# A change to a kernel

A Trainium2 kernel in raw Bass. Each change is traced through the code before it is run; then its result is given, and at the end why.

## The inputs

The reference program's inputs, by name, type and shape:

~~~text
L0_attn_x: float32 [2, 2048, 128]
L0_attn_Wq: float32 [8, 128, 128]
L0_attn_bq: float32 [8, 128]
L0_attn_Wk: float32 [8, 128, 128]
L0_attn_bk: float32 [8, 128]
L0_attn_Wv: float32 [8, 128, 128]
L0_attn_bv: float32 [8, 128]
L0_attn_Wo: float32 [8, 128, 128]
L0_attn_bo: float32 [8, 128]
L0_attn_ln1_s: float32 [8, 128]
L0_attn_ln1_b: float32 [8, 128]
L0_attn_Wf1: float32 [8, 128, 512]
L0_attn_bf1: float32 [8, 512]
L0_attn_Wf2: float32 [8, 512, 128]
L0_attn_bf2: float32 [8, 128]
L0_attn_ln2_s: float32 [8, 128]
L0_attn_ln2_b: float32 [8, 128]
L0_ffn_Wr: float32 [128, 8]
L0_ffn_W1: float32 [8, 128, 512]
L0_ffn_b1: float32 [8, 512]
L0_ffn_W2: float32 [8, 512, 128]
L0_ffn_b2: float32 [8, 128]
~~~

## The kernel

This version passes the check below. Parts that the changes do not touch are left out, as marked.

~~~python
import concourse.bass as bass
from concourse import mybir
from contextlib import ExitStack
L, D, F, E = 8, 128, 512, 8
T, P = 4096, 128
SEQ_TILES = 4
TS = 512
TILES = T // TS
STEPS = L * TILES
TT = T // P
MT = TT + E - 1
MTP = MT + 1
FC = F // P
EPS_LN, EPS_IN, EPS_Z = 1e-6, 1e-5, 1e-6
CQ, CK, CV, CF1 = 0, D, 2 * D, 3 * D
SCOLS = 3 * D + F
CO, CF2, CP = 0, D, D + F
BQ, BK, BV, BO, S1C, B1C, BF2, S2C, B2C, BF1 = range(10)
WCOLS = CP + 9 + FC
PAIRS = MTP // 2
MCOLS = 2 * F + FC
def build(nc, x, spack, wpack, wr, mpack, b2, out):
    f32, f32r, bf16, i32, u32 = mybir.dt.float32, mybir.dt.float32r, mybir.dt.bfloat16, mybir.dt.int32, mybir.dt.uint32
    ALU, ACT, AX = mybir.AluOpType, mybir.ActivationFunctionType, mybir.AxisListType
    ctx = ExitStack()
    with ctx:
        def sb(name, shape, dt=f32):
            return ctx.enter_context(nc.sbuf_tensor(name, shape, dt))
        def sem(name):
            return ctx.enter_context(nc.semaphore(name))
        xs = nc.dram_tensor("moe_in", (MTP * P, D), f32, kind="Internal").ap()
        ys = nc.dram_tensor("moe_out", (MTP * P, D), f32, kind="Internal").ap()
# ... lines 33 to 44 left out
        qz = sb("qz", [P, TILES, TS])
        mq = sb("mq", [P, 4, TS])
        kvz = sb("kvz", [P, 8, TS])
        kz, vz = kvz[:, 0:4, :], kvz[:, 4:8, :]
# ... lines 49 to 63 left out
        kvp = sb("kvp", [P, TILES])
        ks = sb("ks", [P, 2, 6])
        nwo = sb("nwo", [P, 2, D])
        bo2 = sb("bo2", [P, 2])
# ... lines 68 to 101 left out
        my = sb("my", [P, 2, D])
        res = qz[:, 0:4, :].rearrange("p g (a d) -> p g a d", d=D)
        zero = nil[:, 0:TS]
        B = [ctx.enter_context(nc.psum_tensor(f"bank{i}", [P, TS], f32)) for i in range(8)]
        QKV, OB, O2, TOK, HB = B[0:2], B[2], B[3], B[4:6], B[6:8]
        in_x, in_w, in_r = [sem(f"in_x{i}") for i in range(4)], [sem(f"in_w{i}") for i in range(2)], sem("in_r")
        in_s, wh_d, wl_d, xh_d, xl_d, x1h_d, x1l_d = (sem(n) for n in ("in_s", "wh_d", "wl_d", "xh_d", "xl_d", "x1h_d", "x1l_d"))
        consts = sem("consts")
        st0_d, ag0_d, ve0_d, rs0_d, xn_d = sem("st0_d"), sem("ag0_d"), sem("ve0_d"), sem("rs0_d"), sem("xn_d")
        xn_T, xT_d, logits_d, rchain, rexp = sem("xn_T"), sem("xT_d"), sem("logits_d"), sem("rchain"), sem("rexp")
        rdiff, onehot_d, counts_d, slots_d, expid_d = sem("rdiff"), sem("onehot_d"), sem("counts_d"), sem("slots_d"), sem("expid_d")
        zeroed, scattered, gathered = sem("zeroed"), [sem(f"scattered{i}") for i in range(2)], sem("gathered")
        m_w = [sem(f"m_w{i}") for i in range(2)]
        m_T, m_xT, m_f1, m_h, m_f2, m_y, m_st = sem("m_T"), sem("m_xT"), sem("m_f1"), sem("m_h"), sem("m_f2"), sem("m_y"), sem("m_st")
        qkv_mm, qkv_ev, min_d, exp_k, exp_q = (sem(n) for n in ("qkv_mm", "qkv_ev", "min_d", "exp_k", "exp_q"))
        K_d, KV_d, Q_d, cchain, coef_d, nwo_d, bo_mm, bo_d = (sem(n) for n in
            ("K_d", "KV_d", "Q_d", "cchain", "coef_d", "nwo_d", "bo_mm", "bo_d"))
        ln_d, s_d, eq_d = sem("ln_d"), sem("s_d"), sem("eq_d")
        o_mm, o_gelu, h_mm, h_gelu, f2_mm, f2_gelu = (sem(n) for n in ("o_mm", "o_gelu", "h_mm", "h_gelu", "f2_mm", "f2_gelu"))
        y_d, tok_d, bn_d, ag_d, ve_d, rs_d, nrm_d, feat_d, xo_d = ([sem(f"{n}{i}") for i in (1, 2)] for n in
            ("y_d", "tok_d", "bn_d", "ag_d", "ve_d", "rs_d", "nrm_d", "feat_d", "xo_d"))
        fin_T, fin_r1, fin_r2, fin_st = sem("fin_T"), sem("fin_r1"), sem("fin_r2"), [sem(f"fin_st{i}") for i in range(4)]
        block = ctx.enter_context(nc.Block())
        LOOP = range(2, 50)
        PSTEPS = (2, 4, 6, 8, 12, 14)
        PTURN = len(PSTEPS)
        def steps(eng, step, first=-6):
            for j in range(first, LOOP.start):
                step(j, lambda k: 0)
            with eng.Fori(0, len(LOOP) // 16, 1) as turn:
                scaled = {k: eng.snap(turn * int(16 * k)) for k in (0.125, 0.25, PTURN / 16, 1, 1.25, 2, 3, 4, 6, 18)}
                n = scaled.get
                for j in range(LOOP.start, LOOP.start + 16):
                    step(j, n)
            for j in range(LOOP.stop, STEPS + 2):
                step(j, lambda k: 0)
        def ok(i):
            return 0 <= i < STEPS
        def pair(j):
            if j < LOOP.start:
                return None
            if j < LOOP.stop:
                k = (j - LOOP.start) % 16
                return PTURN * ((j - LOOP.start) // 16) + PSTEPS.index(k) if k in PSTEPS else None
            p = PTURN * (len(LOOP) // 16) + (j - LOOP.stop) // 2
            return p if j % 2 == 0 and p < PAIRS else None
        def by_vector(j):
            return j % 2 == 1 or pair(j) is not None
        def bank(a, c):
            return QKV[(3 * a + c) % 2][:, :]
        def tile_of(i):
            return slice(i % TILES * TS, (i % TILES + 1) * TS)
        def lay(i):
            return i // TILES % 2
        def vec(i, c):
            return w[:, lay(i), CP + c:CP + c + 1]
        def seq(i):
            return i // SEQ_TILES % 2
        def nseq(i, n):
            return n(0.25) + i // SEQ_TILES + 1
        def wait_input(eng, a, n):
            if a >= TILES:
                eng.wait_ge(xo_d[1], n(1) + a - TILES + 1)
            else:
                eng.wait_ge(xT_d, a + 1)
            if a >= 1:
                eng.wait_ge(qkv_mm, n(3) + 3 * a)
        def finished(j):
            return {61: (0, 1), 62: (2,), 63: (3, 4), 64: (5,), 65: (6,)}.get(j, ())
        @block.sync
        def _(eng):
# ... lines 173 to 183 left out
            def split_weights(m):
                eng.wait_ge(wl_d, m)
                eng.dma_start(wst[:, :], spack[bass.ds(m, 1), :, :].rearrange("l p c -> p (l c)")).then_inc(in_s, 16)
            def load_experts(row):
                for i in range(2):
                    ex = eng.value_load(exi[0:1, bass.ds(row + i, 1)], min_val=0, max_val=E - 1)
                    eng.dma_start(wm[:, i, :], mpack[bass.ds(ex, 1), :, :].rearrange("e p c -> p (e c)")).then_inc(m_w[i], 16)
                    eng.dma_start(b2r[0:1, i, :], b2[bass.ds(ex, 1), :]).then_inc(m_w[i], 16)
                    eng.dma_start(mx[:, i, :], xs[bass.ds((row + i) * P, P), :]).then_inc(m_w[i], 16)
            def step(j, n):
                if j == 1:
                    eng.wait_ge(expid_d, 1)
                    for half in scattered:
                        eng.wait_ge(half, 16 * TT // 2)
                    load_experts(0)
                if j % TILES == TILES - 1 and 0 < (j + 9) // TILES < L:
                    split_weights(n(0.125) + (j + 9) // TILES)
                if (j + 7) % TILES == 0 and (j + 7) // TILES < L:
                    m = (j + 7) // TILES
                    if m >= 2:
                        eng.wait_ge(xo_d[1], n(1) + j - 1)
                        eng.dma_start(w[:, m % 2, :], wpack[bass.ds(n(0.125) + m, 1), :, :].rearrange("l p c -> p (l c)")).then_inc(in_w[m % 2], 16)
                p = pair(j)
                if p is not None:
                    eng.wait_ge(m_f2, n(PTURN / 16) + p + 1)
                    if p + 1 < PAIRS:
                        load_experts(n(PTURN / 16) * 2 + 2 * (p + 1))
                    eng.wait_ge(m_y, n(PTURN / 16) + p + 1)
                    eng.dma_start(ys[bass.ds((n(PTURN / 16) + p) * (2 * P), 2 * P), :].rearrange("(i p) d -> p i d", i=2), my[:, :, :]).then_inc(m_st, 16)
# ... lines 213 to 220 left out
        def _(eng):
# ... lines 222 to 228 left out
            eng.memset(ones_r[:, :], 1.0).then_inc(consts, 1)
            eng.iota(w8[:, :], [[-1, E]], base=E, channel_multiplier=0, allow_small_or_imprecise_dtypes=True).then_inc(consts, 1)
            eng.iota(tix[:, :], [[1, MTP]], base=0, channel_multiplier=0, allow_small_or_imprecise_dtypes=True).then_inc(consts, 1)
            eng.wait_ge(consts, 10)
            eng.affine_select(out=ident[:, :], in_=ident[:, :], compare_op=ALU.not_equal, fill=1.0,
# ... lines 234 to 236 left out
            def split_weights(a, n):
                eng.wait_ge(in_s, n(2) + 2 * a + 16)
                eng.tensor_tensor(out=wh[:, lay(a), :], in0=wst[:, :], in1=nil[:, :], op=ALU.add).then_inc(wh_d, 1)
                eng.wait_ge(wh_d, n(0.125) + a // TILES + 1)
                eng.tensor_tensor(out=wl[:, lay(a), :], in0=wst[:, :], in1=wh[:, lay(a), :].bitcast(f32), op=ALU.subtract).then_inc(wl_d, 1)
            for c in range(4):
                part = slice(8 * c, 8 * c + 8)
                eng.wait_ge(ag0_d, c + 1)
                eng.tensor_scalar(rs0[:, 0, part], ag0[:, part, 1], EPS_IN, 1.0, ALU.add, ALU.mult).then_inc(ve0_d, 1)
                eng.wait_ge(ve0_d, c + 1)
                eng.tensor_tensor(out=rs0[:, 1, part], in0=rs0[:, 0, part], in1=mhalf[:, part], op=ALU.pow).then_inc(rs0_d, 1)
            split_weights(0, lambda k: 0)
            SCATTER = {-3: (4,), -2: (5, 6), -1: (7, 0), 0: (1, 2), 1: (3,)}
            def scatter(first):
                for t in range(first, first + 4):
                    eng.indirect_dma_start(xs, bass.IndirectOffsetOnAxis(ap=slot[:, t:t + 1], axis=0),
                                           xn[:, t, :], None).then_inc(scattered[t // (TT // 2)], 16)
            def norm_root(g, i, n):
                eng.wait_ge(ag_d[i], n(1) + g + 1)
                eng.tensor_tensor(out=ve[:, i, :], in0=ag[:, i, :, 1], in1=epst[:, :], op=ALU.add).then_inc(ve_d[i], 1)
                eng.wait_ge(ve_d[i], n(1) + g + 1)
                eng.tensor_tensor(out=rstd[:, i, :], in0=ve[:, i, :], in1=mhalf[:, 0:4], op=ALU.pow).then_inc(rs_d[i], 1)
            def gather(j, part):
                if not 57 <= j < 61:
                    return
                if part[0] == 0:
                    eng.wait_ge(m_st, 16 * PAIRS)
                    eng.wait_ge(KV_d, j + 4)
                groups = (*range(4 * (j - 57), 4 * (j - 56)), *range(4 * (j - 53), 4 * (j - 52)))
                for t in (groups[i] for i in part):
                    eng.indirect_dma_start(xg[:, t, :], None, ys,
                                           bass.IndirectOffsetOnAxis(ap=slot[:, t:t + 1], axis=0)).then_inc(gathered, 16)
            def step(j, n):
                a = j + 6
                if ok(j - 2):
                    norm_root(j - 2, 1, n)
                if ok(j):
                    norm_root(j, 0, n)
                if j == -3:
                    eng.wait_ge(slots_d, 1)
                    eng.wait_ge(zeroed, 16 * (MTP * D // TS))
                for q in SCATTER.get(j, ())[1:]:
                    scatter(4 * q)
                gather(j, range(6))
                if ok(a):
                    eng.wait_ge(xh_d, n(1) + a + 1)
                    eng.tensor_tensor(out=xl[:, :], in0=xT[:, tile_of(a)], in1=xh[:, :].bitcast(f32), op=ALU.subtract).then_inc(xl_d, 1)
                if ok(j):
                    eng.wait_ge(x1h_d, n(1) + j + 1)
                    eng.tensor_tensor(out=x1l[:, :], in0=x1[:, j % 2, :], in1=x1h[:, :].bitcast(f32), op=ALU.subtract).then_inc(x1l_d, 1)
                for q in SCATTER.get(j, ())[:1]:
                    scatter(4 * q)
                gather(j, range(6, 8))
                if ok(a + 1) and (a + 1) % TILES == 0:
                    split_weights(a + 1, n)
            steps(eng, step)
        @block.scalar
        def _(eng):
# ... lines 295 to 297 left out
            def probabilities():
                eng.wait_ge(rdiff, 1)
                eng.activation(re[:, :, :].rearrange("p t e -> p (t e)"), rd[:, :, :].rearrange("p t e -> p (t e)"), ACT.Exp).then_inc(rexp, 1)
            def expert_gelus(p, n):
                nc.scalar.preload_act_table_set("gelu_and_others")
                for i in range(2):
                    eng.wait_ge(m_f1, n(PTURN / 16) * 2 + 2 * p + i + 1)
                    for f in range(FC):
                        last = eng.activation(mh[:, i, f, :], HB[i][:, f * P:(f + 1) * P], ACT.Gelu,
                                              bias=wm[:, i, 2 * F + f:2 * F + f + 1])
                    last.then_inc(m_h, 1)
                nc.scalar.preload_act_table_set("gelu_apprx_tanh_and_others")
            def step(j, n):
                if ok(j):
                    if j % SEQ_TILES == 0:
                        eng.wait_ge(bo_d, nseq(j, n))
                    eng.wait_ge(o_mm, n(1) + j + 1)
                    eng.activation(OB[:, :], OB[:, :], ACT.Gelu_apprx_tanh, bias=bo2[:, seq(j):seq(j) + 1]).then_inc(o_gelu, 1)
                v = j + 5
                if ok(v):
                    if v >= 4:
                        eng.wait_ge(KV_d, n(1) + v - 3)
                    eng.wait_ge(qkv_mm, n(3) + 3 * v + 3)
                    eng.wait_ge(qkv_ev, n(3) + 3 * v + 2)
                    eng.activation(vz[:, v % 4, :], QKV[(3 * v + 2) % 2][:, :], ACT.Identity, bias=vec(v, BV)).then_inc(qkv_ev, 1)
                if j == 1:
                    eng.wait_ge(scattered[1], 16 * TT // 2)
                if ok(j - 1):
                    for f in range(FC):
                        eng.wait_ge(h_mm, n(4) + 4 * (j - 1) + f + 1)
                        eng.activation(hb[:, f, :], HB[f % 2][:, :], ACT.Gelu_apprx_tanh, bias=vec(j - 1, BF1 + f)).then_inc(h_gelu, 1)
                if ok(j - 2) and j % 2 == 0:
                    eng.wait_ge(feat_d[1], n(1) + j - 1)
                    eng.activation(xT[:, tile_of(j - 2)], OB[:, :], ACT.Identity, scale=vec(j - 2, S2C), bias=vec(j - 2, B2C)).then_inc(xo_d[1], 1)
                if ok(j + 6) and j % 2 == 0:
                    wait_input(eng, j + 6, n)
                    eng.activation(xh[:, :], xT[:, tile_of(j + 6)], ACT.Copy).then_inc(xh_d, 1)
                if j % 2:
                    window(j, n)
                if pair(j) is not None:
                    expert_gelus(pair(j), n)
                if ok(j - 1):
                    eng.wait_ge(f2_mm, n(1) + j)
                    eng.activation(O2[:, :], O2[:, :], ACT.Gelu_apprx_tanh, bias=vec(j - 1, BF2)).then_inc(f2_gelu, 1)
                if ok(j) and not by_vector(j):
                    eng.wait_ge(feat_d[0], n(1) + j + 1)
                    eng.activation(x1[:, j % 2, :], OB[:, :], ACT.Identity, scale=vec(j, S1C), bias=vec(j, B1C)).then_inc(xo_d[0], 1)
                    eng.wait_ge(xo_d[0], n(1) + j + 1)
                    eng.activation(x1h[:, :], x1[:, j % 2, :], ACT.Copy).then_inc(x1h_d, 1)
                a = j + 6
                if ok(a) and not by_vector(j):
                    if a >= 4:
                        eng.wait_ge(KV_d, n(1) + a - 3)
                        eng.wait_ge(Q_d, n(1) + a - 3)
                    for c, (dst, b) in enumerate(((kz[:, a % 4, :], BK), (qz[:, a % TILES, :], BQ))):
                        eng.wait_ge(qkv_mm, n(3) + 3 * a + c + 1)
                        eng.activation(dst, QKV[(3 * a + c) % 2][:, :], ACT.Identity, bias=vec(a, b)).then_inc(qkv_ev, 1)
            def window(j, n):
                ap = [a for a in (j + 4, j + 5) if ok(a)]
                sp = [g for g in (j + 1, j + 2) if ok(g)]
                if ap or sp:
                    nc.scalar.preload_act_table_set("natural_log_exp_and_others")
                if ap:
                    eng.wait_ge(min_d, n(2) + 2 * ap[-1] + 2)
                for a in ap:
                    eng.activation(mk[:, a % 4, :], mk[:, a % 4, :], ACT.Exp).then_inc(exp_k, 1)
                for a in ap:
                    eng.activation(mq[:, a % 4, :], mq[:, a % 4, :], ACT.Exp).then_inc(exp_q, 1)
                if j == -3:
                    probabilities()
                for g in sp:
                    eng.wait_ge(Q_d, n(1) + g + 1)
                    if g % SEQ_TILES == 0:
                        eng.wait_ge(coef_d, nseq(g, n))
                    eng.activation(sz[:, g % 4, :], qz[:, g % TILES, :], ACT.Ln, scale=ks[:, seq(g), 2:3], bias=one[:, 0:1]).then_inc(ln_d, 1)
                for g in sp:
                    eng.wait_ge(ln_d, n(1) + g + 1)
                    eng.activation(sz[:, g % 4, :], sz[:, g % 4, :], ACT.Exp, scale=-1.0).then_inc(s_d, 1)
                if ap or sp:
                    nc.scalar.preload_act_table_set("gelu_apprx_tanh_and_others")
            steps(eng, step)
        @block.vector
        def _(eng):
            def input_moments(c):
                eng.wait_ge(in_x[c], 16)
                for t in range(8 * c, 8 * c + 8):
                    last = eng.bn_stats(st0[:, t, :], x0[:, t, :])
                last.then_inc(st0_d, 1)
                eng.wait_ge(st0_d, c + 1)
                for t in range(8 * c, 8 * c + 8):
                    last = eng.bn_aggr(ag0[:, t, :], st0[:, t, :])
                last.then_inc(ag0_d, 1)
            def input_scale(c):
                eng.wait_ge(rs0_d, c + 1)
                for t in range(8 * c, 8 * c + 8):
                    eng.tensor_scalar(xn[:, t, :], x0[:, t, :], ag0[:, t, 0:1], rs0[:, 1, t:t + 1],
                                      ALU.subtract, ALU.mult).then_inc(xn_d, 1)
# ... lines 395 to 400 left out
            def link(ins):
                chain[0] += 1
                ins.then_inc(rchain, 1)
                eng.wait_ge(rchain, chain[0])
            lg = B[2][:, 0:TT * E].rearrange("p (t e) -> p t e", e=E)
            def choose():
                eng.wait_ge(logits_d, 1)
                link(eng.tensor_reduce(rmx[:, :], lg, AX.X, ALU.max))
                eng.tensor_tensor(out=rd[:, :, :], in0=lg, in1=rmx[:, :].unsqueeze(2).broadcast_to([P, TT, E]), op=ALU.subtract).then_inc(rdiff, 1)
                eng.wait_ge(rdiff, 1)
                link(eng.tensor_scalar(cand[:, :, :], rd[:, :, :], 0.0, None, ALU.is_ge))
                link(eng.tensor_tensor(out=cand[:, :, :], in0=cand[:, :, :], in1=w8[:, :].unsqueeze(1).broadcast_to([P, TT, E]), op=ALU.mult))
                link(eng.tensor_reduce(cmx[:, :], cand[:, :, :], AX.X, ALU.max))
                link(eng.tensor_tensor(out=oh[:, :, :], in0=cand[:, :, :], in1=cmx[:, :].unsqueeze(2).broadcast_to([P, TT, E]), op=ALU.is_equal))
                eng.tensor_copy(ohb[:, :, :], oh[:, :, :]).then_inc(onehot_d, 1)
            def place():
# ... lines 417 to 419 left out
                for e in range(E):
                    last = eng.tensor_tensor_scan(cum[:, :, e], onest[:, :], tot[:, :, e], 0.0, ALU.mult, ALU.add)
                link(last)
                link(eng.tensor_scalar(ntf[:, 0, :], cum[:, TT - 1, :], float(P - 1), None, ALU.add))
                link(eng.tensor_copy(nti[:, 0, :], ntf[:, 0, :]))
                link(eng.tensor_scalar(nti[:, 1, :], nti[:, 0, :], 7, None, ALU.logical_shift_right))
                link(eng.tensor_copy(ntf[:, 1, :], nti[:, 1, :]))
                link(eng.tensor_tensor_scan(ntf[:, 2, :], onest[:, 0:E], ntf[:, 1, :], 0.0, ALU.mult, ALU.add))
                link(eng.tensor_tensor(out=ntf[:, 3, :], in0=ntf[:, 2, :], in1=ntf[:, 1, :], op=ALU.subtract))
                link(eng.tensor_tensor(out=cum[:, :, :], in0=cum[:, :, :], in1=tot[:, :, :], op=ALU.subtract))
                link(eng.tensor_tensor(out=cum[:, :, :], in0=rank, in1=cum[:, :, :], op=ALU.add))
                link(eng.scalar_tensor_tensor(out=cum[:, :, :], in0=ntf[:, 3, :].unsqueeze(1).broadcast_to([P, TT, E]), scalar=float(P),
                                              in1=cum[:, :, :], op0=ALU.mult, op1=ALU.add))
# ... lines 433 to 435 left out
            def experts_of_tiles():
                link(eng.tensor_scalar(exf[:, :], tix[:, :], 0.0, -1.0, ALU.mult, ALU.add))
                for e in range(E):
                    link(eng.scalar_tensor_tensor(out=exf[:, :], in0=tix[:, :], scalar=ntf[0:1, 3, e:e + 1],
                                                  in1=exf[:, :], op0=ALU.is_ge, op1=ALU.add))
                eng.tensor_copy(exi[:, :], exf[:, :]).then_inc(expid_d, 1)
            def probability():
                eng.wait_ge(rexp, 1)
                link(eng.tensor_reduce(psm[:, :], re[:, :, :], AX.X, ALU.add))
                link(eng.reciprocal(pmax[:, :], psm[:, :]))
            def add(g, i, n):
                if i == 0:
                    eng.wait_ge(o_gelu, n(1) + g + 1)
                    eng.tensor_tensor(out=ybuf[:, 0, :], in0=OB[:, :], in1=xT[:, tile_of(g)], op=ALU.add).then_inc(y_d[0], 1)
                else:
                    eng.wait_ge(f2_gelu, n(1) + g + 1)
                    eng.tensor_tensor(out=ybuf[:, 1, :], in0=O2[:, :], in1=x1[:, g % 2, :], op=ALU.add).then_inc(y_d[1], 1)
            def statistics(g, i, n):
                eng.wait_ge(tok_d[i], n(1) + g + 1)
                for c in range(4):
                    last = eng.bn_stats(st[:, i, c, :], TOK[i][:, c * P:(c + 1) * P])
                last.then_inc(bn_d[i], 1)
            def moments(g, i, n):
                eng.wait_ge(in_x[0], 16)
                eng.wait_ge(bn_d[i], n(1) + g + 1)
                for c in range(4):
                    last = eng.bn_aggr(ag[:, i, c, :], st[:, i, c, :])
                last.then_inc(ag_d[i], 1)
            def scale(g, i, n):
                eng.wait_ge(rs_d[i], n(1) + g + 1)
                for c in range(4):
                    last = eng.tensor_scalar(nbuf[:, i, c * P:(c + 1) * P], TOK[i][:, c * P:(c + 1) * P], ag[:, i, c, 0:1],
                                             rstd[:, i, c:c + 1], ALU.subtract, ALU.mult)
                last.then_inc(nrm_d[i], 1)
            def negatives(a, n):
                eng.wait_ge(qkv_ev, n(3) + 3 * a + 1)
                eng.tensor_scalar(mk[:, a % 4, :], kz[:, a % 4, :], 0.0, None, ALU.min).then_inc(min_d, 1)
                eng.wait_ge(qkv_ev, n(3) + 3 * a + 2)
                eng.tensor_scalar(mq[:, a % 4, :], qz[:, a % TILES, :], 0.0, None, ALU.min).then_inc(min_d, 1)
            def sum_k(a, n):
                eng.wait_ge(exp_k, n(1) + a + 1)
                eng.scalar_tensor_tensor(out=mk[:, a % 4, :], in0=kz[:, a % 4, :], scalar=1.0, in1=mk[:, a % 4, :],
                                         op0=ALU.add, op1=ALU.max, accum_out=kp[:, a % TILES:a % TILES + 1]).then_inc(K_d, 1)
            def sum_kv(a, n):
                eng.wait_ge(K_d, n(1) + a + 1)
                eng.wait_ge(qkv_ev, n(3) + 3 * a + 3)
                eng.scalar_tensor_tensor(out=vz[:, a % 4, :], in0=vz[:, a % 4, :], scalar=1.0, in1=mk[:, a % 4, :],
                                         op0=ALU.mult, op1=ALU.mult, accum_out=kvp[:, a % TILES:a % TILES + 1]).then_inc(KV_d, 1)
            def queries(a, n):
                eng.wait_ge(exp_q, n(1) + a + 1)
                eng.tensor_scalar(mq[:, a % 4, :], mq[:, a % 4, :], -1.0, 1.0, ALU.add, ALU.add).then_inc(eq_d, 1)
                eng.wait_ge(eq_d, n(1) + a + 1)
                eng.scalar_tensor_tensor(out=qz[:, a % TILES, :], in0=qz[:, a % TILES, :], scalar=1.0, in1=mq[:, a % 4, :],
                                         op0=ALU.add, op1=ALU.max).then_inc(Q_d, 1)
            def nth(a, k, n):
                return n(1.25) + 5 * (a // SEQ_TILES) + k
            def whole_sum_k(a, n):
                s, first = seq(a), a % TILES - 3
                eng.wait_ge(K_d, n(1) + a + 1)
                eng.tensor_reduce(ks[:, s, 0:1], kp[:, first:first + 4], AX.X, ALU.add).then_inc(cchain, 1)
                eng.wait_ge(cchain, nth(a, 1, n))
                eng.tensor_scalar(ks[:, s, 2:3], ks[:, s, 0:1], 1.0 / EPS_Z, None, ALU.mult).then_inc(coef_d, 1)
            def alpha(a, n):
                s, first = seq(a), a % TILES - 3
                eng.tensor_scalar(ks[:, s, 3:4], ks[:, s, 0:1], 1e-30, None, ALU.max).then_inc(cchain, 1)
                eng.wait_ge(cchain, nth(a, 2, n))
                eng.reciprocal(ks[:, s, 4:5], ks[:, s, 3:4]).then_inc(cchain, 1)
                eng.wait_ge(KV_d, n(1) + a + 1)
                eng.tensor_reduce(ks[:, s, 1:2], kvp[:, first:first + 4], AX.X, ALU.add).then_inc(cchain, 1)
                eng.wait_ge(cchain, nth(a, 4, n))
                eng.tensor_tensor(out=ks[:, s, 5:6], in0=ks[:, s, 1:2], in1=ks[:, s, 4:5], op=ALU.mult).then_inc(cchain, 1)
                eng.wait_ge(cchain, nth(a, 5, n))
                eng.tensor_scalar(nwo[:, s, :], w[:, lay(a), CO:CO + D], ks[:, s, 5:6], -1.0, ALU.mult, ALU.mult).then_inc(nwo_d, 1)
            def finish(g):
                if g == 0:
                    eng.wait_ge(gathered, 16 * TT)
                eng.wait_ge(fin_T, 4 * (g + 1))
                if g >= 4:
                    eng.wait_ge(fin_st[g % 4], 16)
                eng.tensor_tensor(out=res[:, g % 4, :, :], in0=QKV[g % 2][:, :].rearrange("p (a d) -> p a d", a=4),
                                  in1=x0[:, 4 * g:4 * g + 4, :], op=ALU.add).then_inc(fin_r1, 1)
                eng.wait_ge(fin_r1, g + 1)
                for c in range(4):
                    t = 4 * g + c
                    eng.scalar_tensor_tensor(out=res[:, g % 4, c, :], in0=xg[:, t, :], scalar=pmax[:, t:t + 1],
                                             in1=res[:, g % 4, c, :], op0=ALU.mult, op1=ALU.add).then_inc(fin_r2, 1)
            def step(j, n):
                a, p, g, b = j + 6, pair(j), j + 1, j + 4
                if ok(j) and j % SEQ_TILES == 0:
                    eng.wait_ge(bo_mm, nseq(j, n))
                    eng.tensor_scalar(bo2[:, seq(j):seq(j) + 1], TOK[0][:, 0:1], vec(j, BO), None, ALU.add).then_inc(bo_d, 1)
                if ok(j):
                    add(j, 0, n)
                if ok(j - 2):
                    statistics(j - 2, 1, n)
                if ok(j - 2):
                    moments(j - 2, 1, n)
                if ok(j):
                    statistics(j, 0, n)
                    moments(j, 0, n)
                if pair(j - 1) is not None:
                    d = pair(j - 1)
                    eng.wait_ge(m_f2, n(PTURN / 16) + d + 1)
                    if d >= 1:
                        eng.wait_ge(m_st, n(6) + 16 * d)
                    eng.tensor_copy(my[:, :, :], QKV[a % 2][:, 0:2 * D].rearrange("p (i d) -> p i d", i=2)).then_inc(m_y, 1)
                if ok(j - 2):
                    scale(j - 2, 1, n)
                if p is not None:
                    eng.wait_ge(m_T, n(PTURN / 16) + p + 1)
                    eng.tensor_copy(mxT[:, :, :], QKV[a % 2][:, 0:2 * P].rearrange("p (i t) -> p i t", i=2)).then_inc(m_xT, 1)
                if ok(b) and b % SEQ_TILES == 3:
                    sum_k(b, n)
                    whole_sum_k(b, n)
                if j % 2:
                    if ok(j - 2):
                        eng.wait_ge(feat_d[1], n(1) + j - 1)
                        eng.tensor_scalar(xT[:, tile_of(j - 2)], OB[:, :], vec(j - 2, S2C), vec(j - 2, B2C), ALU.mult, ALU.add).then_inc(xo_d[1], 1)
                    if ok(a):
                        wait_input(eng, a, n)
                        eng.tensor_copy(xh[:, :], xT[:, tile_of(a)]).then_inc(xh_d, 1)
                if ok(j):
                    scale(j, 0, n)
                if ok(b) and j % 2:
                    if b % SEQ_TILES == 3:
                        sum_kv(b, n)
                    else:
                        sum_k(b, n)
                if j % 2 == 0:
                    if ok(b):
                        sum_k(b, n)
                        sum_kv(b, n)
                    for i in (b - 1, b):
                        if ok(i):
                            queries(i, n)
                if ok(j) and by_vector(j):
                    eng.wait_ge(feat_d[0], n(1) + j + 1)
                    eng.tensor_scalar(x1[:, j % 2, :], OB[:, :], vec(j, S1C), vec(j, B1C), ALU.mult, ALU.add).then_inc(xo_d[0], 1)
                    eng.wait_ge(xo_d[0], n(1) + j + 1)
                    eng.tensor_copy(x1h[:, :], x1[:, j % 2, :]).then_inc(x1h_d, 1)
                if ok(a) and by_vector(j):
                    if a >= 4:
                        eng.wait_ge(KV_d, n(1) + a - 3)
                    eng.wait_ge(qkv_ev, n(3) + 3 * a)
                    eng.wait_ge(qkv_mm, n(3) + 3 * a + 1)
                    eng.tensor_scalar(kz[:, a % 4, :], bank(a, 0), vec(a, BK), None, ALU.add).then_inc(qkv_ev, 1)
                if ok(b) and b % SEQ_TILES == 3:
                    alpha(b, n)
                if ok(a) and by_vector(j):
                    eng.wait_ge(qkv_mm, n(3) + 3 * a + 2)
                    eng.tensor_scalar(qz[:, a % TILES, :], bank(a, 1), vec(a, BQ), None, ALU.add).then_inc(qkv_ev, 1)
                if ok(b) and j % 2 and b % SEQ_TILES != 3:
                    sum_kv(b, n)
                if ok(a - 1) and j % 2 == 0 and p is None:
                    negatives(a - 1, n)
                if j == -6:
                    choose()
                if j == -4:
                    place()
                if j == -3:
                    probability()
                if j == -2:
                    experts_of_tiles()
                if ok(j - 1):
                    add(j - 1, 1, n)
                if ok(a - 1) and j % 2 == 0 and p is not None:
                    negatives(a - 1, n)
                if ok(a) and j % 2 == 0:
                    negatives(a, n)
                for i in finished(j):
                    finish(i)
            steps(eng, step)
            finish(TILES - 1)
        @block.tensor
        def _(eng):
            def logits(first, last):
                eng.wait_ge(in_r, 16)
                for t in range(first, last):
                    eng.wait_ge(xT_d, t // 4 + 1)
                    product = eng.matmul(B[2][:, t * E:(t + 1) * E], xT[:, t * P:(t + 1) * P], wrs[:, :], start=True, stop=True)
                if last == TT:
                    product.then_inc(logits_d, 1)
            eng.wait_ge(consts, 12)
# ... lines 619 to 627 left out
            def counts():
                eng.wait_ge(onehot_d, 1)
                ohv = ohb[:, :, :].rearrange("p t e -> p (t e)")
                eng.matmul(B[3][:, 0:TT * E], onesb[:, :], ohv, start=True, stop=True)
                eng.matmul(B[4][:, 0:TT * E], tri[:, :], ohv, start=True, stop=True).then_inc(counts_d, 1)
            def W(i, c, width=D):
                return w[:, lay(i), c:c + width]
            def to_tokens(g, i, n):
                eng.wait_ge(y_d[i], n(1) + g + 1)
                if g >= 1:
                    eng.wait_ge(nrm_d[i], n(1) + g)
                for c in range(4):
                    last = eng.transpose(TOK[i][:, c * P:(c + 1) * P], ybuf[:, i, c * P:(c + 1) * P], ident[:, :])
                last.then_inc(tok_d[i], 1)
            def to_features(g, i, n):
                eng.wait_ge(nrm_d[i], n(1) + g + 1)
                if i == 0 and g >= 2:
                    eng.wait_ge(xo_d[1], n(1) + g - 1)
                if i == 1 and g + 2 >= STEPS:
                    eng.wait_ge(xo_d[0], STEPS)
                    eng.wait_ge(xo_d[1], g)
                for c in range(4):
                    last = eng.transpose(OB[:, c * P:(c + 1) * P], nbuf[:, i, c * P:(c + 1) * P], ident[:, :])
                last.then_inc(feat_d[i], 1)
            def of_upper(out, i, c, high):
                eng.matmul(out, wh[:, lay(i), c:c + P], high, start=True, stop=False)
                eng.matmul(out, wl[:, lay(i), c:c + P], high, start=False, stop=False)
            def of_lower(out, i, c, low):
                return eng.matmul(out, wh[:, lay(i), c:c + P], low, start=False, stop=True)
            def expert_rows(p, a, n):
                for i in range(2):
                    eng.wait_ge(m_w[i], n(18) + 48 * p + 48)
                eng.wait_ge(qkv_ev, n(3) + 3 * a - 1)
                for i in range(2):
                    last = eng.transpose(QKV[a % 2][:, i * P:(i + 1) * P], mx[:, i, :], ident[:, :])
                last.then_inc(m_T, 1)
            def expert_up(p, n):
                eng.wait_ge(m_xT, n(PTURN / 16) + p + 1)
                for i in range(2):
                    for f in range(FC):
                        last = eng.matmul(HB[i][:, f * P:(f + 1) * P], wm[:, i, f * P:(f + 1) * P], mxT[:, i, :],
                                          start=True, stop=True)
                    last.then_inc(m_f1, 1)
            def expert_down(p, a, i, n):
                if i == 0:
                    eng.wait_ge(qkv_ev, n(3) + 3 * a + 2)
                for f in range(FC):
                    eng.matmul(QKV[(a + 1) % 2][:, i * D:(i + 1) * D], mh[:, i, f, :], wm[:, i, F + f * D:F + (f + 1) * D],
                               start=(f == 0), stop=False)
                last = eng.matmul(QKV[(a + 1) % 2][:, i * D:(i + 1) * D], ones_r[:, :], b2r[:, i, :], start=False, stop=True)
                if i == 1:
                    last.then_inc(m_f2, 1)
            def project(a, n):
                if a % TILES == 0:
                    eng.wait_ge(in_w[lay(a)], n(1) + a // (2 * TILES) * 16 + 16)
                    eng.wait_ge(wl_d, n(0.125) + a // TILES + 1)
                eng.wait_ge(xh_d, n(1) + a + 1)
                for c in range(2):
                    if 3 * a + c >= 2:
                        eng.wait_ge(qkv_ev, n(3) + 3 * a + c - 1)
                    of_upper(bank(a, c), a, (CK, CQ)[c], xh[:, :])
            def project_lower(a, n):
                eng.wait_ge(xl_d, n(1) + a + 1)
                for c in range(2):
                    of_lower(bank(a, c), a, (CK, CQ)[c], xl[:, :]).then_inc(qkv_mm, 1)
            def project_v(a, n):
                eng.wait_ge(qkv_ev, n(3) + 3 * a + 1)
                of_upper(bank(a, 2), a, CV, xh[:, :])
                of_lower(bank(a, 2), a, CV, xl[:, :]).then_inc(qkv_mm, 1)
            def hidden(g, f, n):
                for c in (f, f + 1):
                    if 4 * g + c >= 2:
                        eng.wait_ge(h_gelu, n(4) + 4 * g + c - 1)
                    of_upper(HB[c % 2][:, :], g, CF1 + c * P, x1h[:, :])
                if f == 0:
                    eng.wait_ge(x1l_d, n(1) + g + 1)
                for c in (f, f + 1):
                    of_lower(HB[c % 2][:, :], g, CF1 + c * P, x1l[:, :]).then_inc(h_mm, 1)
            def last_transposes(g):
                eng.wait_ge(xo_d[1], STEPS - TILES + g + 1)
                if g < 2:
                    eng.wait_ge(qkv_ev, 3 * STEPS)
                else:
                    eng.wait_ge(fin_r1, g - 1)
                for c in range(4):
                    eng.transpose(QKV[g % 2][:, c * P:(c + 1) * P], xT[:, g * TS + c * P:g * TS + (c + 1) * P], ident[:, :]).then_inc(fin_T, 1)
            def step(j, n):
                a, p, g = j + 6, pair(j), j - 1
                def attend():
                    eng.wait_ge(s_d, n(1) + j + 1)
                    if j % SEQ_TILES == 0:
                        eng.wait_ge(nwo_d, nseq(j, n))
                    if j >= 1:
                        eng.wait_ge(xo_d[0], n(1) + j)
                    eng.matmul(OB[:, :], nwo[:, seq(j), :], sz[:, j % 4, :], start=True, stop=True).then_inc(o_mm, 1)
                if ok(j) and j % SEQ_TILES != 0:
                    attend()
                if ok(a - 1):
                    project_v(a - 1, n)
                if ok(g):
                    eng.wait_ge(x1h_d, n(1) + g + 1)
                    if pair(j - 1) is not None:
                        eng.wait_ge(m_h, n(PTURN / 16) * 2 + 2 * pair(j - 1) + 2)
                    hidden(g, 0, n)
                if ok(j) and j % SEQ_TILES == 0:
                    eng.wait_ge(nwo_d, nseq(j, n))
                    if j >= 1:
                        eng.wait_ge(nrm_d[0], n(1) + j)
                    eng.matmul(TOK[0][:, 0:1], W(j, CO), ks[:, seq(j), 5:6], start=True, stop=True).then_inc(bo_mm, 1)
                    attend()
                if ok(j - 2):
                    to_tokens(j - 2, 1, n)
                if pair(j - 1) is not None:
                    expert_down(pair(j - 1), a - 1, 0, n)
                if ok(j):
                    to_tokens(j, 0, n)
                if ok(g):
                    hidden(g, 2, n)
                if pair(j - 1) is not None:
                    expert_down(pair(j - 1), a - 1, 1, n)
                if p is not None:
                    expert_rows(p, a, n)
                if ok(g) and g >= 1:
                    eng.wait_ge(y_d[1], n(1) + g)
                for f in range(FC):
                    if f == 2:
                        if ok(j - 2):
                            to_features(j - 2, 1, n)
                        if p is not None:
                            if ok(g):
                                eng.wait_ge(h_gelu, n(4) + 4 * g + FC)
                            expert_up(p, n)
                    if ok(g):
                        eng.wait_ge(h_gelu, n(4) + 4 * g + f + 1)
                        last = eng.matmul(O2[:, :], W(g, CF2 + f * D), hb[:, f, :], start=(f == 0), stop=(f == FC - 1))
                        if f == FC - 1:
                            last.then_inc(f2_mm, 1)
                if ok(j) and not j % 2:
                    to_features(j, 0, n)
                if ok(a):
                    if pair(j - 1) is not None:
                        eng.wait_ge(m_y, n(PTURN / 16) + pair(j - 1) + 1)
                    project(a, n)
                if ok(j) and j % 2:
                    to_features(j, 0, n)
                if ok(a):
                    project_lower(a, n)
                if j == -5:
                    counts()
                for i in finished(j):
                    last_transposes(i)
            steps(eng, step)
            last_transposes(TILES - 1)
def kernel(**inputs):
    import numpy as np
    import concourse.bacc as bacc
    from concourse import mybir as mb
    from concourse.bass_utils import run_bass_kernel_spmd as run
    a = {k: np.asarray(v) for k, v in inputs.items()}
    at = {k[8:]: v for k, v in a.items() if k.startswith("L0_attn_")}
    ff = {k[7:]: v for k, v in a.items() if k.startswith("L0_ffn_")}
    vecs = [at[n][:, :, None] for n in ("bq", "bk", "bv", "bo", "ln1_s", "ln1_b", "bf2", "ln2_s", "ln2_b")]
    wf2 = at["Wf2"].reshape(L, FC, P, D).transpose(0, 2, 1, 3).reshape(L, P, FC * D)
    bf1 = at["bf1"].reshape(L, FC, P).transpose(0, 2, 1)
# ... lines 792 to 798 left out
    args = [nc.dram_tensor(n, v.shape, mb.dt.from_np(v.dtype), kind="ExternalInput").ap() for n, v in arrays.items()]
    o = nc.dram_tensor("out", (T, D), mb.dt.float32, kind="ExternalOutput").ap()
    build(nc, *args, o)
    r = run(nc, [arrays], core_ids=[0])
    return r.results[0]["out"].reshape(2, T // 2, D)
~~~

## The check

Each version is built for the chip and then run in the instruction-level simulator with its race detector on. The run must end, and the outputs must be finite and agree with the reference within bounds. A version can fail by a data race, a semaphore race, a deadlock, NaN or inf, wrong values, a read of memory that it has not written, or a refusal by the build. The simulator fills memory that was never written with NaN and refuses most reads of bytes that still belong to an earlier tile.

## Change 1, to the kernel above

~~~diff
--- before.py
+++ after.py
@@ -123,7 +123,7 @@
         fin_T, fin_r1, fin_r2, fin_st = sem("fin_T"), sem("fin_r1"), sem("fin_r2"), [sem(f"fin_st{i}") for i in range(4)]
         block = ctx.enter_context(nc.Block())
         LOOP = range(2, 50)
-        PSTEPS = (2, 4, 6, 8, 12, 14)
+        PSTEPS = (3, 5, 7, 9, 11, 13)
         PTURN = len(PSTEPS)
         def steps(eng, step, first=-6):
             for j in range(first, LOOP.start):
@@ -144,9 +144,9 @@
                 k = (j - LOOP.start) % 16
                 return PTURN * ((j - LOOP.start) // 16) + PSTEPS.index(k) if k in PSTEPS else None
             p = PTURN * (len(LOOP) // 16) + (j - LOOP.stop) // 2
-            return p if j % 2 == 0 and p < PAIRS else None
+            return p if j % 2 and p < PAIRS else None
         def by_vector(j):
-            return j % 2 == 1 or pair(j) is not None
+            return j % 2 == 0 or pair(j) is not None
         def bank(a, c):
             return QKV[(3 * a + c) % 2][:, :]
         def tile_of(i):
@@ -326,13 +326,13 @@
                     for f in range(FC):
                         eng.wait_ge(h_mm, n(4) + 4 * (j - 1) + f + 1)
                         eng.activation(hb[:, f, :], HB[f % 2][:, :], ACT.Gelu_apprx_tanh, bias=vec(j - 1, BF1 + f)).then_inc(h_gelu, 1)
-                if ok(j - 2) and j % 2 == 0:
+                if ok(j - 2) and j % 2:
                     eng.wait_ge(feat_d[1], n(1) + j - 1)
                     eng.activation(xT[:, tile_of(j - 2)], OB[:, :], ACT.Identity, scale=vec(j - 2, S2C), bias=vec(j - 2, B2C)).then_inc(xo_d[1], 1)
-                if ok(j + 6) and j % 2 == 0:
+                if ok(j + 6) and j % 2:
                     wait_input(eng, j + 6, n)
                     eng.activation(xh[:, :], xT[:, tile_of(j + 6)], ACT.Copy).then_inc(xh_d, 1)
-                if j % 2:
+                if j % 2 == 0:
                     window(j, n)
                 if pair(j) is not None:
                     expert_gelus(pair(j), n)
@@ -363,7 +363,7 @@
                     eng.activation(mk[:, a % 4, :], mk[:, a % 4, :], ACT.Exp).then_inc(exp_k, 1)
                 for a in ap:
                     eng.activation(mq[:, a % 4, :], mq[:, a % 4, :], ACT.Exp).then_inc(exp_q, 1)
-                if j == -3:
+                if j == -4:
                     probabilities()
                 for g in sp:
                     eng.wait_ge(Q_d, n(1) + g + 1)
@@ -520,7 +520,8 @@
                     eng.scalar_tensor_tensor(out=res[:, g % 4, c, :], in0=xg[:, t, :], scalar=pmax[:, t:t + 1],
                                              in1=res[:, g % 4, c, :], op0=ALU.mult, op1=ALU.add).then_inc(fin_r2, 1)
             def step(j, n):
-                a, p, g, b = j + 6, pair(j), j + 1, j + 4
+                a, p, b = j + 6, pair(j), j + 4
+                last_pair = ok(b) and b % SEQ_TILES == 2
                 if ok(j) and j % SEQ_TILES == 0:
                     eng.wait_ge(bo_mm, nseq(j, n))
                     eng.tensor_scalar(bo2[:, seq(j):seq(j) + 1], TOK[0][:, 0:1], vec(j, BO), None, ALU.add).then_inc(bo_d, 1)
@@ -544,10 +545,11 @@
                 if p is not None:
                     eng.wait_ge(m_T, n(PTURN / 16) + p + 1)
                     eng.tensor_copy(mxT[:, :, :], QKV[a % 2][:, 0:2 * P].rearrange("p (i t) -> p i t", i=2)).then_inc(m_xT, 1)
-                if ok(b) and b % SEQ_TILES == 3:
+                if last_pair:
                     sum_k(b, n)
-                    whole_sum_k(b, n)
-                if j % 2:
+                    sum_k(b + 1, n)
+                    whole_sum_k(b + 1, n)
+                if j % 2 == 0:
                     if ok(j - 2):
                         eng.wait_ge(feat_d[1], n(1) + j - 1)
                         eng.tensor_scalar(xT[:, tile_of(j - 2)], OB[:, :], vec(j - 2, S2C), vec(j - 2, B2C), ALU.mult, ALU.add).then_inc(xo_d[1], 1)
@@ -556,15 +558,17 @@
                         eng.tensor_copy(xh[:, :], xT[:, tile_of(a)]).then_inc(xh_d, 1)
                 if ok(j):
                     scale(j, 0, n)
-                if ok(b) and j % 2:
+                if ok(b):
                     if b % SEQ_TILES == 3:
+                        sum_kv(b, n)
+                        alpha(b, n)
+                    elif last_pair:
                         sum_kv(b, n)
                     else:
                         sum_k(b, n)
-                if j % 2 == 0:
-                    if ok(b):
-                        sum_k(b, n)
-                        sum_kv(b, n)
+                        if j % 2:
+                            sum_kv(b, n)
+                if j % 2:
                     for i in (b - 1, b):
                         if ok(i):
                             queries(i, n)
@@ -577,16 +581,12 @@
                     if a >= 4:
                         eng.wait_ge(KV_d, n(1) + a - 3)
                     eng.wait_ge(qkv_ev, n(3) + 3 * a)
-                    eng.wait_ge(qkv_mm, n(3) + 3 * a + 1)
-                    eng.tensor_scalar(kz[:, a % 4, :], bank(a, 0), vec(a, BK), None, ALU.add).then_inc(qkv_ev, 1)
-                if ok(b) and b % SEQ_TILES == 3:
-                    alpha(b, n)
-                if ok(a) and by_vector(j):
-                    eng.wait_ge(qkv_mm, n(3) + 3 * a + 2)
-                    eng.tensor_scalar(qz[:, a % TILES, :], bank(a, 1), vec(a, BQ), None, ALU.add).then_inc(qkv_ev, 1)
-                if ok(b) and j % 2 and b % SEQ_TILES != 3:
+                    for c, (dst, v) in enumerate(((kz[:, a % 4, :], BK), (qz[:, a % TILES, :], BQ))):
+                        eng.wait_ge(qkv_mm, n(3) + 3 * a + c + 1)
+                        eng.tensor_scalar(dst, bank(a, c), vec(a, v), None, ALU.add).then_inc(qkv_ev, 1)
+                if ok(b) and j % 2 == 0 and not last_pair:
                     sum_kv(b, n)
-                if ok(a - 1) and j % 2 == 0 and p is None:
+                if ok(a - 1) and j % 2 and p is None:
                     negatives(a - 1, n)
                 if j == -6:
                     choose()
@@ -598,9 +598,9 @@
                     experts_of_tiles()
                 if ok(j - 1):
                     add(j - 1, 1, n)
-                if ok(a - 1) and j % 2 == 0 and p is not None:
+                if ok(a - 1) and j % 2 and p is not None:
                     negatives(a - 1, n)
-                if ok(a) and j % 2 == 0:
+                if ok(a) and j % 2:
                     negatives(a, n)
                 for i in finished(j):
                     finish(i)
@@ -720,7 +720,12 @@
                     if j >= 1:
                         eng.wait_ge(xo_d[0], n(1) + j)
                     eng.matmul(OB[:, :], nwo[:, seq(j), :], sz[:, j % 4, :], start=True, stop=True).then_inc(o_mm, 1)
-                if ok(j) and j % SEQ_TILES != 0:
+                if ok(j) and j % SEQ_TILES == 0:
+                    eng.wait_ge(nwo_d, nseq(j, n))
+                    if j >= 1:
+                        eng.wait_ge(nrm_d[0], n(1) + j)
+                    eng.matmul(TOK[0][:, 0:1], W(j, CO), ks[:, seq(j), 5:6], start=True, stop=True).then_inc(bo_mm, 1)
+                if ok(j):
                     attend()
                 if ok(a - 1):
                     project_v(a - 1, n)
@@ -729,12 +734,6 @@
                     if pair(j - 1) is not None:
                         eng.wait_ge(m_h, n(PTURN / 16) * 2 + 2 * pair(j - 1) + 2)
                     hidden(g, 0, n)
-                if ok(j) and j % SEQ_TILES == 0:
-                    eng.wait_ge(nwo_d, nseq(j, n))
-                    if j >= 1:
-                        eng.wait_ge(nrm_d[0], n(1) + j)
-                    eng.matmul(TOK[0][:, 0:1], W(j, CO), ks[:, seq(j), 5:6], start=True, stop=True).then_inc(bo_mm, 1)
-                    attend()
                 if ok(j - 2):
                     to_tokens(j - 2, 1, n)
                 if pair(j - 1) is not None:
@@ -762,13 +761,13 @@
                         last = eng.matmul(O2[:, :], W(g, CF2 + f * D), hb[:, f, :], start=(f == 0), stop=(f == FC - 1))
                         if f == FC - 1:
                             last.then_inc(f2_mm, 1)
-                if ok(j) and not j % 2:
+                if ok(j) and j % 2:
                     to_features(j, 0, n)
                 if ok(a):
                     if pair(j - 1) is not None:
                         eng.wait_ge(m_y, n(PTURN / 16) + pair(j - 1) + 1)
                     project(a, n)
-                if ok(j) and j % 2:
+                if ok(j) and j % 2 == 0:
                     to_features(j, 0, n)
                 if ok(a):
                     project_lower(a, n)
~~~

### Trace

1. Hunks in order.
- `PSTEPS` becomes (3,5,7,9,11,13). The tail of `pair` takes odd j, and `by_vector` takes even j or pair steps.
- Scalar: the xT write (`xo_d[1]`) and xh copy (`xh_d`) move to odd j, `window` (mk, mq, sz) to even j, and `probabilities` to j = -4.
- Vector: the name `g` goes and `last_pair` is new. `sum_k`, `whole_sum_k`, `sum_kv`, `alpha`, `queries` and `negatives` are re-placed (kp, kvp, ks, nwo, `cchain`, `coef_d`). The xT and xh work moves to even j, and the K/Q evictions become one loop.
- Tensor: the `bo_mm` matmul (TOK[0]) and `attend` (OB) move to the head of the step. The two `to_features(j, 0)` places swap parity.

2. Pairs. With LOOP.start 2, k = 3..13 gives j = 5,7,9,11,13,15, all odd, six per turn. Three turns give p 0..17. In the tail j = 51 gives 18 and j = 53 gives 19; j = 55 gives 20, which is not below PAIRS = 40/2 = 20. k = 15 is not a pair, so `pair(j - 1)` at j = 2 and j = 50 is None on every turn. PTURN is still 6, so `n(6)` and `n(18)` keep their scale.

3. Does sync stall? At j = 7 it waits for `m_f2` and `m_y`, produced in step 8. At j = 9 the layer-2 load comes first, waiting `xo_d[1]` >= 8, which is the xT write of tile 7 in step 9. `project(16)` needs it in step 10. The pair wait at j = 9 follows the DMA, so it delays nothing earlier. Layer 0's slot of `w` has its last readers (BF2, S2C, B2C of tile 7) before that count.

4. Feature exponentials. `negatives` at odd j covers a = j+5 and j+6; j = -5 covers 0 and 1. `window` at -4 takes 0 and 1 and waits `min_d` >= 4, which is exactly met. At j = 58 it takes 62 and 63, produced at j = 57. Every tile appears once. `negatives(1)` needs `qkv_ev` >= 5: K0,Q0 by vector at -6, V0 then K1,Q1 by scalar at -5. Does the vector hold them up? The scalar evictions need no vector work later than its K0 and Q0 evictions at -6, so this closes.

5. Sums. b = j+4. b = 0 (j = -4): `sum_k(0)` in the middle, `sum_kv(0)` at `if ok(b) and j % 2 == 0 and not last_pair`. b = 1: both in the middle. b = 2: `sum_k(2)`, `sum_k(3)`, `whole_sum_k(3)`, then `sum_kv(2)`. b = 3: `sum_kv(3)`, `alpha(3)`. K_d and KV_d rise in tile order; the last `last_pair` is b = 62 and covers 63. `cchain` takes 1 from `whole_sum_k` and 4 from `alpha`, matching `nth` with five per sequence.

6. Could window and vector wait on each other? At j = 2 the vector's `sum_k(7)` needs `exp_k` >= 8, and scalar's window at j = 2 issues the exponentials of 6 and 7 first. Only afterwards does scalar wait `coef_d` >= 2 for g = 4, which `whole_sum_k(7)` supplies. Before its window scalar needs `h_mm` of tile 1. Tensor reaches `hidden(1,2)` after `to_tokens(2,0)`, fed by the vector's `add(2,0)`, which precedes `last_pair`. No cycle. At j = -2 the same holds with tiles 2,3 and g = 0.

7. Queries. Odd j handles j+3 and j+4, whose `exp_q` came in window j-1. Window j wants Q_d for j+1 and j+2; step j-1 did j+2 and j+3, and step j-3 did j+1. The last are 62, 63 at j = 59, and the last `Ln` is g = 63 at j = 62 on qz slot 7, outside `res` (slots 0 to 3). Its `ks` slot cannot be replaced, since no later sequence exists.

8. Slot reuse. mk and mq slots of a = j+6 last held tile j+2, whose sums ran in step j-2, as did its query. sz slot of g = j+2 held j-2, read by `attend(j-2)`; scalar has waited `o_mm` for j. ks[0] is rewritten for tiles 8..11 at j = 6, and `Ln` of g = 3 ran in window 2, ahead of window 6's exponentials which that write awaits. nwo[0] is rewritten at j = 7 after `attend(3)`. All ordered by waits.

9. Shared counters with two engines. `qkv_ev`: vector waits `3 * a` before its pair; scalar's K/Q follow its own V(a-1), which waited 3v+2, and V(a) waits 3a+2. `xh_d`: `wait_input` needs `qkv_mm` >= 3a, hence the prior xh was used. `xo_d[1]`: `to_features(g, 0)` waits g-1 before the next LayerNorm output can reach OB. `xo_d[0]`: `attend` waits j. Swapping parity leaves each chain intact.

10. Early `bo_mm`. TOK[0] is overwritten after `nrm_d[0]` >= j, the end of `scale(j-1,0)`. ks column 5 and nwo come from `alpha` at odd step j-1: alpha(3) at -1, alpha(7) at 3. The vector reads column 0 before `add(j,0)`, and `to_tokens(j,0)` waits `y_d[0]`. `attend` enters OB after `xo_d[0]` >= j, so x1(j-1) has left it. The Trainium skill's PSUM page faults two engines on one bank and quadrant at once; each handover here carries a semaphore.

11. Even step on vector: x1 waits `feat_d[0]`, now after `project`. `project` needs xh (vector, earlier), `qkv_ev` 3a (scalar V(a-1), early) and `m_y` (vector, earlier). No cycle. Odd step: scalar's xh waits `qkv_mm` 3a, from `project_v(a-1)` early in the step. At a pair step its gelus wait `expert_up`, which needs only the h gelus and the mxT copy, both earlier.

12. Expert banks. `expert_rows` uses QKV[a % 2] after Q(a-1) leaves; `expert_down` uses the other bank after Q(a). These depend on a alone, and K(a+1) waits `m_y`. Parity of j does not enter.

13. Router. `probabilities` waits `rdiff` from `choose` at -6; `probability` at -3 waits `rexp`. It now may overlap `place`; any storage shared by re with place's buffers is in lines left out. Printed lines show separate names.

14. Tail. Gather at j = 57..60 wants KV_d 61..64; `sum_kv` of 60..63 runs at steps 56..59. `m_st` completes after step 54. `finish` does not use the removed `g`; the loop name `v` shadows nothing used. Operands keep engine and memory kinds: vector tensor_scalar from PSUM to SBUF as before.

15. Forecast: the parity shift is carried through consistently, with the sequence phase handled by `last_pair`. The riskiest access is the even-step `Ln` using ks[2], closed by `eng.wait_ge(coef_d, nseq(g, n))` after the same window's exponentials. Residual doubt is buffer sharing in omitted declarations around the earlier sz and re writes. A pass is expected.

Verdict before the run: it passes the check (chance of passing: 83 in 100).

### Result

The version passed the check.

## Why change 1 passed

A near version failed with a data race:

~~~text
PsumBankConflict: PSUM bank conflict (core 0): PE WRITE(bank6) and the earlier Activation READ(bank6) both use PSUM bank 6, partitions 0-31, and nothing orders them: the earlier instruction is Activation instruction #298 and engine PE is only synchronized with Activation instructions through #294.
Prior Instruction I-2317 : ACT Activation out=[dt.float32@mh_set+384:[[1024, 128], [1, 128]]] in=[dt.float32@bank6_set+384:[[512, 128], [1, 128]], dt.float32@wm_set+1027:[[2056, 128], [1, 1]], 1, 0] func=ActivationFunctionType.Gelu  update:S[m_h]++1
[cut]
~~~

From that version to this one:

~~~diff
--- before.py
+++ after.py
@@ -124,5 +124,5 @@
         block = ctx.enter_context(nc.Block())
         LOOP = range(2, 50)
-        PSTEPS = (3, 5, 7, 9, 13, 15)
+        PSTEPS = (3, 5, 7, 9, 11, 13)
         PTURN = len(PSTEPS)
         def steps(eng, step, first=-6):
~~~

The place that could most easily break is the step after an expert pair. `step` is emitted once for j = 2..17 inside `Fori`, so the first body step serves j = 2, 18 and 34. At j = 2 `pair(1)` is None, because `j < LOOP.start`. Everything guarded by `pair(j - 1) is not None` is therefore missing from that step: `eng.wait_ge(m_h, ...)`, `expert_down`, the copy into `my` and the `m_y` wait ahead of `project`. A pair at k = 15 (j = 17) would lose its second half.

`PSTEPS = (3, 5, 7, 9, 11, 13)` prevents this: the last pair in a turn is at j = 15 and its follow-up at j = 16, in the same body. The old tuple ended at 14, with its follow-up at j = 17, the last body step.

The near version's tuple ended at 15. Its message matches: the earlier Activation is the Gelu on `bank6` (HB[0]) with `wm` column 1027, which is i = 0, f = 3, updating `m_h`. PE then writes `bank6` synchronized only through #294. The message does not name the write; it is likely `hidden`'s first matmul without the `m_h` wait. The code decides the missing wait. The bank conflict is the message's, and the Trainium skill's PSUM page agrees. The `m_f2` that `expert_down` would never raise could also stall sync: not run.

The trace in hindsight. Step 2 decided it: "k = 15 is not a pair, so `pair(j - 1)` at j = 2 and j = 50 is None on every turn". The recount agrees, but the step does not say that the `m_h` wait guarding HB hangs on this, and step 12 treats QKV only. Step 15 put the chief risk at `Ln` and ks instead.

Step 8 has a false detail: "whose sums ran in step j-2". For tile 3 (j = 1), `sum_k(3)` runs at j = -2, which is j-3; only `sum_kv(3)` and its query run at j = -1. The ordering still holds.

Step 13 and the doubt in step 15 rest on left-out declarations. The pass settles them for this check, not for the chip.

To carry over. To carry over, when step indices of a pipelined task move inside an unrolled hardware-loop body, check that the task's follow-up, guarded by a build-time test on the previous step, still falls in the same body, since its waits vanish otherwise if that test is false at the first body step.
